# A change to a kernel

A Trainium2 kernel in raw Bass. Each change is traced through the code before it is run; then its result is given, and at the end why.

## The inputs

The reference program's inputs, by name, type and shape:

~~~text
x: float32 [16, 512, 128]
adj: int32 [16, 512, 512]
L0_gnn_W_msg: float32 [128, 128]
L0_gnn_W_upd: float32 [128, 128]
L0_gnn_bias: float32 [128]
L0_ffn_Wq_pk: float32 [128, 1024]
L0_ffn_pk_keys: float32 [2, 128, 8, 64]
L0_ffn_Wq: float32 [128, 1024]
L0_ffn_keys_table: float32 [131072, 128]
L0_ffn_values_table: float32 [131072, 128]
L0_ffn_Wo: float32 [1024, 128]
~~~

## The kernel

This version passes the check below. Parts that the changes do not touch are left out, as marked.

~~~python
from concourse import bass, mybir
from concourse.alu_op_type import AluOpType as ALU
F32 = mybir.dt.float32
BF16 = mybir.dt.bfloat16
U32 = mybir.dt.uint32
I32 = mybir.dt.int32
ACT = mybir.ActivationFunctionType
AX = mybir.AxisListType
P = 128
B, N, D = 16, 512, 128
T = N // P
H = 8
SIDES, NKEYS, DKEY = 2, 128, 64
TOPK = 16
ROWS = NKEYS * NKEYS
GH = H - 1
DENSE = H - 1
SLOTS = GH * T
TOKENS = P // TOPK
GATHERS = P // TOKENS
BANDS = 4
PER_BAND = GATHERS // BANDS
BAND = P // BANDS
HALF_PASSES = NKEYS // 2
PASSES = 2 * HALF_PASSES
CHUNK = 4
KEYS = 2 * CHUNK
CHUNKS = PASSES // CHUNK
ONE = (1, 1, 1, 1, 1)
SIX = (2, 1, 1, 1, 1)
FEW = (1, 1, 0, 0, 0)
NONE = (0, 0, 0, 0, 0)
MIDDLE = [ONE] + [FEW] * 2 + [ONE] * 12 + [FEW] * 2 + [ONE] * 11
ENDING = [SIX] + [FEW] * 2 + [SIX] * 12 + [FEW] * 2 + [SIX] * 2 + [ONE] * 6 + [NONE] * 3
OWN = {15: 0, 16: 1}
LEFT = {1: 2, 2: 3}
OWN_LAST = {15: 0, 16: 1, 25: 2, 26: 3}
PREP = {1: 0, 0: 20}
RUN = [TOPK // (i + 1) for i in range(TOPK)]
START = [sum(RUN[:i]) for i in range(TOPK)]
NCAND = sum(RUN)
GROUPS = []
# ... lines 43 to 45 left out
    else:
        GROUPS.append([_i, 1])
PAIRS = [(0, 2), (2, 2)]
FIRST_TILES = [(0, 1), (1, 1), (2, 2)]
LOWEST = -3.4e38
EPS = 1e-5
SCALE = float(D) ** -0.5
def buf(h):
    return 2 if h == GH - 1 else h % 2
def got_no(n):
    return n % 3 if n < SLOTS - 1 else 1
def got_back(n):
    return next(d for d in range(1, 6) if got_no((n - d) % SLOTS) == got_no(n))
def attend_no(b, n, left, first, last):
    dense = set(OWN_LAST if last else OWN) | (set() if first else set(LEFT))
    place = n + len([m for m in dense if m < n]) + left
    return place if first else b * (SLOTS + T) + (place - 2)
def program(nc, x, adj, w_msg, w_upd, bias, wqpk_t, keys_t, wq, table, dense, wo, out):
    def sb(name, shape, dt=F32):
        return nc.alloc_sbuf_tensor(name, shape, dt)
    def pb(name):
        return nc.alloc_psum_tensor(name, [P, 512], F32)
    sem = nc.alloc_semaphore
    tab = [sb(f"tab{i}", [P, KEYS, 2 * D]) for i in range(2)]
    wqpk_sb = tab[0][0:DKEY, :, :].rearrange("p a d -> p (a d)")
    keys_sb = tab[1][0:DKEY, :, :].rearrange("p a d -> p (a d)")
    w_hu = sb("w_hu", [P, 2 * D])
    bias_all = sb("bias_all", [P, D])
    w_sim = sb("w_sim", [P, H * SIDES * NKEYS])
    wq_sb = sb("wq_sb", [P, H * D])
    wo_sb = sb("wo_sb", [P, H, D])
    ident = sb("ident", [P, P])
    ident_b = sb("ident_b", [P, P], BF16)
    mask = sb("mask", [P, N])
    group_of = sb("group_of", [P, GATHERS])
    token_of = sb("token_of", [P, TOKENS])
    band_mask = sb("band_mask", [P, PER_BAND, BAND])
    iota_i = sb("iota_i", [P, NKEYS], I32)
    iota_f = sb("iota_f", [P, NKEYS])
    x_in = sb("x_in", [P, T, D])
    adj_i = sb("adj_i", [P, T, N], I32)
    adj_f = sb("adj_f", [P, T, N])
    stats = sb("stats", [P, T, 6])
    meanvar = sb("meanvar", [P, T, 2])
    var = sb("var", [P, T])
    sd = sb("sd", [P, T])
    rstd = sb("rstd", [P, T])
    rstd2 = sb("rstd2", [P, T])
    xn = sb("xn", [P, T, D])
    xnT = xn[:, :, :].rearrange("p t d -> p (t d)")
    hu = sb("hu", [P, T, 2 * D + 1])
    deg = sb("deg", [P, T])
    degpos = sb("degpos", [P, T])
    x2 = sb("x2", [P, T, D])
    upd = x2
    x2nT = sb("x2nT", [P, N])
    sim = sb("sim", [P, T, SIDES * NKEYS])
    sim_rest = sb("sim_rest", [P, 2 * SIDES, NKEYS])
    top_v = sb("top_v", [P, T, SIDES, TOPK])
    top_i = sb("top_i", [P, T, SIDES, TOPK], U32)
    top_f = sb("top_f", [P, T, SIDES, TOPK])
    cand = sb("cand", [P, T, NCAND])
    cand_rest = sb("cand_rest", [P, T, NCAND])
    best = sb("best", [P, T, TOPK])
    place = sb("place", [P, T, TOPK], U32)
    onehot = sb("onehot", [P, 2, TOPK, NCAND])
    gap = sb("gap", [P, T, TOPK])
    wexp = sb("wexp", [P, T, TOPK])
    wsum = sb("wsum", [P, T])
    rows = sb("rows", [P, T * GATHERS], U32)
    spread = sb("spread", [P, T, GATHERS, BAND])
    chosen = sb("chosen", [P, 2, 2, TOPK])
    lifted = sb("lifted", [P, 2, 2, TOKENS, TOPK])
    qT = [sb(f"qT{i}", [P, N]) for i in range(3)]
    got = [sb(f"got{i}", [P, GATHERS, 2 * D]) for i in range(3)]
    kv = sb("kv", [P, T, 2 * D])
    keyT = sb("keyT", [P, N])
    neg = sb("neg", [P, N])
    neg_max = sb("neg_max", [P, 1])
    prob = sb("prob", [P, N])
    prob_sum = sb("prob_sum", [P, 1])
    prob_inv = sb("prob_inv", [P, 1])
    probT = sb("probT", [P, N])
    headT = sb("headT", [P, P])
    acc = sb("acc", [P, T, D])
    fin = sb("fin", [P, T, D])
    sim_d = sb("sim_d", [P, T, SIDES * NKEYS])
    top_v_d = sb("top_v_d", [P, 2, SIDES, TOPK])
    top_i_d = sb("top_i_d", [P, 2, SIDES, TOPK], U32)
    top_f_d = sb("top_f_d", [P, 2, SIDES, TOPK])
    cand_d = sb("cand_d", [P, 2, NCAND])
    rest_d = sb("rest_d", [P, 2, NCAND])
    left_d = sb("left_d", [P, 2, NCAND])
    taken_d = sb("taken_d", [P, 2, NCAND])
    best_d = sb("best_d", [P, 2, TOPK])
    gap_d = sb("gap_d", [P, 2, TOPK])
    wexp_d = sb("wexp_d", [P, 2, TOPK])
    z_inv = sb("z_inv", [P, T])
    put = sb("put", [P, 2, SIDES, TOPK])
    hits = sb("hits", [P, TOPK, NKEYS], BF16)
    count_sb = sb("count_sb", [P, 2, NKEYS])
    rank1 = sb("rank1", [P, T, NKEYS])
    shift1 = sb("shift1", [P, T, NKEYS])
    expo = [sb(f"expo{i}", [P, 4, NKEYS]) for i in range(2)]
    wide = [sb(f"wide{i}", [P, 4, NKEYS]) for i in range(2)]
    wideT = [sb(f"wideT{i}", [P, 4 * P]) for i in range(2)]
    kv_d = sb("kv_d", [P, T, 2 * D])
    keyT_d = sb("keyT_d", [P, N])
    qT_d = sb("qT_d", [P, N])
    front_ps = [pb("front_ps0"), pb("front_ps1")]
    comb_ps = pb("comb_ps")
    score_ps = pb("score_ps")
    probT_ps = pb("probT_ps")
# ... lines 159 to 163 left out
    headT_ps = score_ps[:, 0:P]
    moved_ps = score_ps[:, 256:256 + 4 * GATHERS].rearrange("p (q g) -> p q g", q=4)
    sum_ps = comb_ps[:, 256:512].rearrange("p (i k) -> p i k", i=2)
    in_token_ps = const_ps[:, 0:TOKENS]
    iota_ps = const_ps[:, 16:16 + NCAND]
    cand_row = const_ps[:, 128:128 + 2 * NCAND].rearrange("p (t c) -> p t c", t=2)
# ... lines 170 to 182 left out
    gap_ready, wexp_ready, rows_ready = sem("gap_ready"), sem("wexp_ready"), sem("rows_ready")
    lifted_ready, moved_ready, spread_ready = sem("lifted_ready"), sem("moved_ready"), sem("spread_ready")
    gathered = [sem(f"gathered{t}") for t in range(T)]
    gathered_end = [sem(f"gathered_end{i}") for i in range(PER_BAND)]
    combined, kv_copied = sem("combined"), sem("kv_copied")
    keyT_ready, keyT_copied = sem("keyT_ready"), sem("keyT_copied")
# ... lines 189 to 201 left out
    chain = sem("chain")
    held = sem("held")
    def past(n):
        return max(n, 0) if isinstance(n, int) else n
    def schedule(eng, first, batch):
        first()
        batch(0, first=True)
        with eng.Fori(1, B - 1) as b:
            batch(b)
        batch(B - 1, last=True)
# ... lines 212 to 215 left out
        def load_x(b):
            sp.dma_start(x_in[:, :, :], x[b].rearrange("(t p) d -> p t d", p=P)).then_inc(x_loaded, 16)
        def load_adj(b):
            sp.dma_start(adj_i[:, :, :], adj[b].rearrange("(t p) j -> p t j", p=P)).then_inc(adj_loaded, 16)
        def store(b):
            sp.wait_ge(fin_ready, (b + 1) * T)
            sp.dma_start(out[b].rearrange("(t p) d -> p t d", p=P), fin[:, :, :]).then_inc(out_stored, 16)
            sp.wait_ge(out_stored, (b + 1) * 16)
            sp.sem_inc(fin_free, 1)
        def load_chunk(b, c, first=False):
            if not (first and c < 2):
                sp.wait_ge(dense_done, b * PASSES + (c - 1) * CHUNK)
            k = (c % (CHUNKS // 2)) * KEYS
            sp.dma_start(tab[c % 2][:, :, :], dense[:, k:k + KEYS, :]).then_inc(tab_loaded[c % 2], 16)
# ... lines 230 to 255 left out
    def _(pool):
# ... lines 257 to 264 left out
        def first():
            pass
        def batch(b, first=False, last=False):
            for n in range(SLOTS):
# ... lines 269 to 272 left out
                if not (first and n < 3):
                    pool.wait_ge(combined, slot - (got_back(n) - 1))
                    pool.sem_inc(held, 1)
                for c in range(PER_BAND):
                    for g in range(c, GATHERS, PER_BAND):
                        pool.indirect_dma_start(
                            out=got[got_no(n)][:, g, :], out_offset=None, in_=table,
                            in_offset=bass.IndirectOffsetOnAxis(
                                ap=rows[:, t * GATHERS + g:t * GATHERS + g + 1], axis=0),
                        ).then_inc(gathered_end[c] if last and n == SLOTS - 1 else gathered[t], 16)
        schedule(pool, first, batch)
    @block.tensor
    def _(pe):
        def fold():
            pe.wait_ge(keys_loaded, 2 * 16)
            for g in range(SIDES * H // 4):
                if g >= 2:
                    pe.wait_ge(fold_copied, g - 1)
                for j in range(4):
                    c = (g * 4 + j) * P
                    last = pe.matmul(fold_ps[g % 2][:, j * P:(j + 1) * P], wqpk_sb[:, c:c + P],
                                     keys_sb[:, c:c + P], start=True, stop=True)
                last.then_inc(fold_ready, 1)
            pe.wait_ge(fold_copied, SIDES * H // 4)
        def transpose_xn(m):
            pe.wait_ge(xn_ready, m + 1)
            for t in range(T):
                last = pe.transpose(front_ps[0][:, t * P:(t + 1) * P], xn[:, t, :], ident[:, :])
            last.then_inc(xnT_ready, 1)
        def gnn_hu(b):
            pe.wait_ge(xnT_copied, b * 2 + 1)
            for i in range(2):
                for t in (2 * i, 2 * i + 1):
                    last = pe.matmul(front_ps[1 - i][:, (t % 2) * 2 * D:(t % 2 + 1) * 2 * D],
                                     xnT[:, t * P:(t + 1) * P], w_hu[:, :], start=True, stop=True)
                last.then_inc(hu_ready, 1)
        def gnn_msg(b):
            pe.wait_ge(adj_cast, b + 1)
            pe.wait_ge(hu_copied, b * 2 + 2)
            for i in range(2):
                for t in (2 * i, 2 * i + 1):
                    for j in range(T):
                        last = pe.matmul(front_ps[1 - i][:, (t % 2) * 2 * D:(t % 2) * 2 * D + D + 1],
                                         adj_f[:, j, t * P:(t + 1) * P], hu[:, j, 0:D + 1],
                                         start=(j == 0), stop=(j == T - 1))
                last.then_inc(msg_ready, 1)
        def front(b, h, last=False):
            f = b * GH + h
            if h == 0:
                pe.wait_ge(xnT_copied, b * 2 + 2)
# ... lines 323 to 341 left out
        def front_dense(b, half, f):
            pe.wait_ge(sim_copied, f * 2 + 2)
            pe.wait_ge(xnT_copied, b * 2 + 2)
            for t in (2 * half, 2 * half + 1):
                last = pe.matmul(front_ps[1][:, (t % 2) * 256:(t % 2 + 1) * 256], x2nT[:, t * P:(t + 1) * P],
                                 w_sim[:, DENSE * 256:(DENSE + 1) * 256], start=True, stop=True)
            last.then_inc(sim_d_ready, 1)
        def query_dense(b):
            pe.wait_ge(q_copied, b * GH + 2)
            pe.matmul(front_ps[0][:, :], wq_sb[:, DENSE * D:(DENSE + 1) * D], x2nT[:, :], start=True,
                      stop=True).then_inc(q_d_ready, 1)
        def add_hits(b, half, g):
            m = b * 8 + (half * 4 + g)
            pe.wait_ge(hits_ready, m + 1)
            pe.wait_ge(sum_taken, m)
            for a in range(TOPK):
                mm = pe.matmul(sum_ps[:, g % 2, :], ident_b[:, :], hits[:, a, :], start=(a == 0),
                               stop=(a == TOPK - 1))
            mm.then_inc(sum_ready, 1)
        def move(m, t0, nt):
            pe.wait_ge(lifted_ready, m + (t0 + nt))
            for q in range(2):
                for u in range(nt):
                    mm = pe.matmul(moved_ps[:, 2 * q + u, :], lifted[:, u, q, :, :].rearrange("p e r -> p (e r)"),
                                   group_of[:, :], start=True, stop=True)
            mm.then_inc(moved_ready, nt)
        def turn(b, k):
            m = b * PASSES + k
            pe.wait_ge(wide_ready, m + 1)
            pe.wait_ge(wideT_copied, m)
            for q in range(4):
                mm = pe.transpose(wideT_ps[:, q * P:(q + 1) * P], wide[k % 2][:, q, :], ident[:, :])
            mm.then_inc(wideT_ready, 1)
        def multiply(b, k):
            m = b * PASSES + k
# ... lines 377 to 383 left out
            for u in range(2):
                for v in range(2):
                    mm = pe.matmul(dense_ps[:, v * 2 * D:(v + 1) * 2 * D],
                                   wideT[k % 2][:, (2 * u + v) * P:(2 * u + v + 1) * P],
                                   tab[(k // CHUNK) % 2][:, (2 * k + u) % KEYS, :],
                                   start=(r == 0 and u == 0 and v == 0), stop=(r == HALF_PASSES - 1 and u == 1),
                                   skip_group_check=True)
            mm.then_inc(dense_done, 1)
        def passes(b, k0, count, first):
            for k in range(k0, k0 + count):
                if k >= 2:
                    multiply(b, k - 2)
                elif not first:
                    multiply(b - 1, PASSES + k - 2)
                turn(b, k)
            return k0 + count
        def key_transpose(a, t, src, copied, done):
            pe.wait_ge(copied, done)
            pe.wait_ge(added, a)
            pe.transpose(keyT_ps, src[:, t, 0:D], ident[:, :]).then_inc(keyT_ready, 1)
        def scores(a, t, queries, keys):
            pe.wait_ge(keyT_copied, a + 1)
            pe.matmul(score_ps[:, 0:(t + 1) * P], queries[:, t * P:(t + 1) * P], keys[:, 0:(t + 1) * P],
                      start=True, stop=True).then_inc(scored, 1)
        def prob_transpose(a, t):
            pe.wait_ge(prob_ready, a + 1)
            for j in range(t + 1):
                last = pe.transpose(probT_ps[:, j * P:(j + 1) * P], prob[:, j * P:(j + 1) * P], ident[:, :])
            last.then_inc(probT_ready, 1)
        def values(a, t, src):
            pe.wait_ge(probT_copied, a + 1)
            for j in range(t + 1):
                last = pe.matmul(headT_ps, src[:, j, D:2 * D], probT[:, j * P:(j + 1) * P],
                                 start=(j == 0), stop=(j == t))
            last.then_inc(headT_ready, 1)
        def project(a, h):
            pe.wait_ge(headT_copied, a + 1)
            pe.matmul(proj_ps, headT[:, :], wo_sb[:, h, :], start=True, stop=True).then_inc(projected, 1)
        def first():
# ... lines 423 to 439 left out
            for t, nt in FIRST_TILES:
                if t:
                    pe.wait_ge(rows_ready, t)
                    pe.wait_ge(spread_ready, t)
                move(0, t, nt)
            front_dense(0, 0, 0)
            for g in range(4):
                add_hits(0, 0, g)
        def batch(b, first=False, last=False):
            plan = ENDING if last else MIDDLE
            k = 0
            for n in range(SLOTS):
                h, t = n // T, n % T
                slot, s = b * SLOTS + n, b * GH + h
                w = plan[n]
                if t == 0:
                    if h < GH - 1:
                        front(b, h + 1, last)
                    elif not last:
                        front(b + 1, 0)
                    if h == 0:
                        front_dense(b, 1, b * GH + 1)
                    if h == GH - 2 and not last:
                        pe.wait_ge(q_copied, b * GH + GH)
                        transpose_xn(b * 2 + 3)
                        front_dense(b + 1, 0, b * GH + (GH - 1))
                if n == 3:
                    query_dense(b)
                if last and n == SLOTS - 3:
                    multiply(b, PASSES - 2)
                    multiply(b, PASSES - 1)
                end = last and n == SLOTS - 1
                if not end:
                    pe.wait_ge(gathered[t], s * (GATHERS * 16) + GATHERS * 16)
                pe.wait_ge(spread_ready, s * T + (T if t >= 2 else 2))
                pe.wait_ge(kv_copied, slot)
                sums = 4 + min(4, max(0, n - PREP[1] - 3)) + (0 if last else min(4, max(0, n - PREP[0] - 3)))
                pe.wait_ge(sum_taken, b * 8 + sums)
                for c in range(PER_BAND):
                    if end:
                        pe.wait_ge(gathered_end[c], BANDS * 16)
                    for j in range(BANDS):
                        g = j * PER_BAND + c
                        mm = pe.matmul(comb_ps[j * BAND:(j + 1) * BAND, 0:2 * D], spread[:, t, g, :],
                                       got[got_no(n)][:, g, :], start=(c == 0), stop=(c == PER_BAND - 1))
                mm.then_inc(combined, 1)
                a = attend_no(b, n, 0, first, last)
                k = passes(b, k, w[0], first)
                if n == 11 and not last:
                    pe.wait_ge(q_copied, b * GH + 4)
                    transpose_xn(b * 2 + 2)
                if n == 13 and not last:
                    pe.wait_ge(q_copied, b * GH + 5)
                    gnn_hu(b + 1)
                if n == 14 and not last:
                    gnn_msg(b + 1)
                key_transpose(a, t, kv, kv_copied, slot + 1)
                k = passes(b, k, w[1], first)
                if t == 0:
                    pe.wait_ge(q_copied, s + 1)
                if t == 2 and not (last and h == GH - 1):
                    pe.wait_ge(spread_ready, (s + 1) * T + 2)
                    pe.wait_ge(rows_ready, (s + 1) * T + 2)
                if t == 0:
                    pe.wait_ge(spread_ready, s * T + T)
                    pe.wait_ge(rows_ready, s * T + T)
                scores(a, t, qT[buf(h)], keyT)
                k = passes(b, k, w[2], first)
                k = passes(b, k, w[3], first)
                prob_transpose(a, t)
                k = passes(b, k, w[4], first)
                if PREP[1] + 3 <= n <= PREP[1] + 6:
                    add_hits(b, 1, n - PREP[1] - 3)
                if PREP[0] + 3 <= n <= PREP[0] + 6 and not last:
                    add_hits(b + 1, 0, n - PREP[0] - 3)
                values(a, t, kv)
                project(a, h)
                tile, of = None, b
                if n in (OWN_LAST if last else OWN):
                    tile = (OWN_LAST if last else OWN)[n]
                elif n in LEFT and not first:
                    tile, of = LEFT[n], b - 1
                if tile is not None:
# ... lines 523 to 529 left out
                    project(a, DENSE)
                if t in (1, 3) and not (last and h == GH - 1):
                    move((s + 1) * T, *PAIRS[t // 2])
        schedule(pe, first, batch)
    @block.scalar
    def _(act):
        def copy(dst, src, scale=1.0):
            return act.activation(dst, src, ACT.Copy, scale=scale)
        def fold():
            for g in range(SIDES * H // 4):
                act.wait_ge(fold_ready, g + 1)
                copy(w_sim[:, g * 512:(g + 1) * 512], fold_ps[g % 2][:, :]).then_inc(fold_copied, 1)
        def root(m):
            act.wait_ge(var_ready, m + 1)
            act.activation(sd[:, :], var[:, :], ACT.Sqrt).then_inc(sd_ready, 1)
        def gnn_xnT(b):
            act.wait_ge(xnT_ready, b * 2 + 1)
            copy(xnT, front_ps[0][:, :]).then_inc(xnT_copied, 1)
        def gnn_adj(b):
            act.wait_ge(adj_loaded, b * 16 + 16)
            copy(adj_f[:, :, :], adj_i[:, :, :]).then_inc(adj_cast, 1)
        def gnn_hu(b):
            for i in range(2):
                act.wait_ge(hu_ready, b * 2 + i + 1)
                ps = front_ps[1 - i][:, :].rearrange("p (t c) -> p t c", t=2)
                copy(hu[:, 2 * i:2 * i + 2, 0:D], ps[:, :, 0:D])
                copy(hu[:, 2 * i:2 * i + 2, D + 1:], ps[:, :, D:2 * D]).then_inc(hu_copied, 1)
        def gnn_out(b):
            act.wait_ge(xnT_ready, b * 2 + 2)
            copy(x2nT[:, :], front_ps[0][:, :]).then_inc(xnT_copied, 1)
        def front(b, h):
            f = b * GH + h
            for i in range(2):
                act.wait_ge(sim_ready, f * 2 + i + 1)
                act.wait_ge(sim_used, past(f * T + (2 * i - 2)))
                copy(sim[:, 2 * i:2 * i + 2, :], front_ps[i][:, :]).then_inc(sim_copied, 1)
            act.wait_ge(q_ready, f + 1)
            copy(qT[buf(h)][:, :], front_ps[0][:, :], scale=SCALE).then_inc(q_copied, 1)
        def front_dense(b, half):
            act.wait_ge(sim_d_ready, b * 2 + (half + 1))
            copy(sim_d[:, 2 * half:2 * half + 2, :], front_ps[1][:, :]).then_inc(sim_d_copied, 1)
        def query_dense(b):
            act.wait_ge(q_d_ready, b + 1)
            copy(qT_d[:, :], front_ps[0][:, :], scale=SCALE).then_inc(q_d_copied, 1)
        def weights(m, t, nt):
            act.wait_ge(gap_ready, m + (t + nt))
            act.activation(wexp[:, t:t + nt, :], gap[:, t:t + nt, :], ACT.Exp).then_inc(wexp_ready, nt)
        def weights_dense(b, half):
            act.wait_ge(gap_d_ready, b * 2 + (half + 1))
            act.activation(wexp_d[:, :, :], gap_d[:, :, :], ACT.Exp).then_inc(wexp_d_ready, 1)
# ... lines 580 to 591 left out
        def take_wideT(b, k):
            m = b * PASSES + k
            act.wait_ge(wideT_ready, m + 1)
            act.wait_ge(dense_done, past(m - 1))
            copy(wideT[k % 2][:, :], wideT_ps[:, :]).then_inc(wideT_copied, 1)
        def take_dense(b, half):
            act.wait_ge(dense_done, b * PASSES + (half + 1) * HALF_PASSES)
            act.wait_ge(z_ready, b * 2 + (half + 1))
            for v in range(2):
                t = 2 * half + v
                copy(kv_d[:, t, :], dense_ps[:, v * 2 * D:(v + 1) * 2 * D],
                     scale=z_inv[:, t:t + 1]).then_inc(kv_d_copied, 1)
        def passes(b, k0, count, first, last):
            for k in range(k0, k0 + count):
                if k == HALF_PASSES + 2:
                    take_dense(b, 0)
                if k == 2 and not first:
                    take_dense(b - 1, 1)
                if k:
                    take_wideT(b, k - 1)
                elif not first:
                    take_wideT(b - 1, PASSES - 1)
                if k + 2 < PASSES:
                    raise_(b, k + 2)
                elif not last:
                    raise_(b + 1, k + 2 - PASSES)
            return k0 + count
        def take_keyT(a, t, keys):
            act.wait_ge(keyT_ready, a + 1)
            copy(keys[:, t * P:(t + 1) * P], keyT_ps).then_inc(keyT_copied, 1)
        def exponent(a, t):
            act.wait_ge(neg_ready, a + 1)
            act.activation(prob[:, 0:(t + 1) * P], neg[:, 0:(t + 1) * P], ACT.Exp, bias=neg_max[:, :],
                           scale=-1.0, accum_out=prob_sum[:, :]).then_inc(prob_ready, 1)
        def take_probT(a, t):
            act.wait_ge(probT_ready, a + 1)
            copy(probT[:, 0:(t + 1) * P], probT_ps[:, 0:(t + 1) * P]).then_inc(probT_copied, 1)
        def take_headT(a):
            act.wait_ge(headT_ready, a + 1)
            copy(headT[:, :], headT_ps).then_inc(headT_copied, 1)
        def first():
# ... lines 633 to 641 left out
            for t, nt in FIRST_TILES:
                weights(0, t, nt)
            front_dense(0, 0)
            weights_dense(0, 0)
            raise_(0, 0)
            raise_(0, 1)
        def batch(b, first=False, last=False):
            plan = ENDING if last else MIDDLE
            k = 0
            for n in range(SLOTS):
                h, t = n // T, n % T
                slot, s = b * SLOTS + n, b * GH + h
                w = plan[n]
                if t == 0:
                    if h < GH - 1:
                        front(b, h + 1)
                    elif not last:
                        front(b + 1, 0)
                    if h == 0:
                        front_dense(b, 1)
                    if h == GH - 2 and not last:
                        gnn_out(b + 1)
                        front_dense(b + 1, 0)
                if n == 3:
                    query_dense(b)
                if last and n == SLOTS - 3:
                    take_wideT(b, PASSES - 1)
                    take_dense(b, 1)
                half, of_d, o = None, b, n - PREP[1]
                if o <= 6:
                    half = 1
                elif n >= PREP[0] and not last:
                    half, of_d, o = 0, b + 1, n - PREP[0]
                a = attend_no(b, n, 0, first, last)
                k = passes(b, k, w[0], first, last)
                act.wait_ge(combined, slot + 1)
                copy(kv[:, t, :], comb_ps[:, 0:2 * D]).then_inc(kv_copied, 1)
                k = passes(b, k, w[1], first, last)
                take_keyT(a, t, keyT)
                if n == 9 and not last:
                    root(b * 2 + 2)
                if n == 11 and not last:
                    gnn_xnT(b + 1)
                if n == 12 and not last:
                    gnn_adj(b + 1)
                if n == 13 and not last:
                    gnn_hu(b + 1)
                if n == 17 and not last:
                    root(b * 2 + 3)
                k = passes(b, k, w[2], first, last)
                if t in (1, 3) and not (last and h == GH - 1):
                    weights((s + 1) * T, *PAIRS[t // 2])
                if half is not None and o == 2:
                    weights_dense(of_d, half)
                exponent(a, t)
                k = passes(b, k, w[3], first, last)
                take_probT(a, t)
                k = passes(b, k, w[4], first, last)
                take_headT(a)
                tile = None
                if n in (OWN_LAST if last else OWN):
                    tile = (OWN_LAST if last else OWN)[n]
                elif n in LEFT and not first:
                    tile = LEFT[n]
                if tile is not None:
                    a = attend_no(b, n, 1, first, last)
                    take_keyT(a, tile, keyT_d)
                    exponent(a, tile)
                    take_probT(a, tile)
                    take_headT(a)
        schedule(act, first, batch)
    @block.vector
    def _(dve):
        count = [0]
        def link(instruction):
            instruction.then_inc(chain, 1)
            count[0] += 1
            return count[0]
        def after(n):
            dve.wait_ge(chain, n)
        def restart():
            after(count[0])
            dve.sem_clear(chain)
            count[0] = 0
        def setup():
            dve.wait_ge(consts, 3)
            link(dve.tensor_reduce(token_of[:, :], ident[:, :].rearrange("p (e r) -> p e r", r=TOPK), AX.X, ALU.add))
            link(dve.tensor_reduce(group_of[:, :], ident[:, :].rearrange("p (g e) -> p g e", e=TOKENS), AX.X, ALU.add))
            link(dve.tensor_reduce(in_token_ps, ident[:, :].rearrange("p (g e) -> p e g", e=TOKENS), AX.X, ALU.add))
            link(dve.tensor_copy(ident_b[:, :], ident[:, :]))
            link(dve.tensor_copy(iota_f[:, :], iota_i[:, :]))
            c = link(dve.memset(band_mask[:, :, :], 0.0))
            after(c)
            for i in range(PER_BAND):
                link(dve.tensor_copy(band_mask[:, i, i * TOKENS:(i + 1) * TOKENS], token_of[:, :]))
            for u in range(2):
                link(dve.tensor_scalar(put[:, u, 1, :], iota_f[:, 0:TOPK], -1.0, float(TOPK), ALU.mult, ALU.add))
            link(dve.tensor_copy(iota_ps, iota_i[:, 0:NCAND]))
            after(link(dve.memset(hu[:, :, D:D + 1], 1.0)))
            dve.sem_inc(ones_ready, 1)
            restart()
        def norm_stats(src):
            for t in range(T):
                a = link(dve.bn_stats(stats[:, t, :], src[:, t, :]))
            for t in range(T):
                after(a - T + 1 + t)
                c = link(dve.bn_aggr(meanvar[:, t, :], stats[:, t, :]))
            after(c)
            dve.tensor_scalar(var[:, :], meanvar[:, :, 1], EPS, None, ALU.add).then_inc(var_ready, 1)
        def norm_scale(src, m):
            dve.wait_ge(sd_ready, m + 1)
            dve.sem_inc(held, 1)
            after(link(dve.reciprocal(rstd[:, :], sd[:, :])))
            after(link(dve.tensor_tensor(rstd2[:, :], rstd[:, :], rstd[:, :], ALU.mult)))
            after(link(dve.tensor_tensor(rstd2[:, :], rstd2[:, :], var[:, :], ALU.mult)))
            after(link(dve.tensor_scalar(rstd2[:, :], rstd2[:, :], -0.5, 1.5, ALU.mult, ALU.add)))
            after(link(dve.tensor_tensor(rstd[:, :], rstd[:, :], rstd2[:, :], ALU.mult)))
            for t in range(T):
                a = link(dve.tensor_scalar(xn[:, t, :], src[:, t, :], meanvar[:, t, 0:1], rstd[:, t:t + 1],
                                           ALU.subtract, ALU.mult))
            after(a)
            dve.sem_inc(xn_ready, 1)
        def gnn_in(b):
            dve.wait_ge(x_loaded, b * 16 + 16)
            dve.sem_inc(held, 1)
            norm_stats(x_in)
        def gnn_msg(b, first_batch=False):
            for i in range(2):
                dve.wait_ge(msg_ready, b * 2 + i + 1)
                dve.sem_inc(held, 1)
                ps = front_ps[1 - i][:, :].rearrange("p (t c) -> p t c", t=2)
# ... lines 773 to 776 left out
                after(link(dve.reciprocal(d, d)))
                after(link(dve.tensor_tensor(d, d, g, ALU.mult)))
                for t in (2 * i, 2 * i + 1):
                    a = link(dve.scalar_tensor_tensor(upd[:, t, :], ps[:, t % 2, 0:D], deg[:, t:t + 1],
                                                      hu[:, t, D + 1:], ALU.mult, ALU.add))
            after(a)
            after(link(dve.tensor_tensor(upd[:, :, :], upd[:, :, :],
                                         bias_all[:, :].unsqueeze(1).broadcast_to([P, T, D]), ALU.add)))
            after(link(dve.scalar_tensor_tensor(x2[:, :, :], upd[:, :, :], 0.0, x_in[:, :, :], ALU.max, ALU.add)))
            dve.sem_inc(x_used, 1)
# ... lines 787 to 803 left out
        def rank(f, t0, nt, phase):
            if phase == 0:
                dve.wait_ge(sim_copied, f * 2 + (t0 // 2 + 1))
                dve.sem_inc(held, 1)
            top_sixteen(phase, [(sim[:, t0 + u, p * NKEYS:(p + 1) * NKEYS], sim_rest[:, 2 * u + p, :],
                                 top_v[:, t0 + u, p, :], top_i[:, t0 + u, p, :])
                                for u in range(nt) for p in range(SIDES)])
            if phase == 4:
                after(count[0])
                dve.sem_inc(sim_used, nt)
        def rank_dense(b, half, phase):
            if phase == 0:
                dve.wait_ge(sim_d_copied, b * 2 + (half + 1))
                dve.sem_inc(held, 1)
            top_sixteen(phase, [(sim_d[:, 2 * half + u, p * NKEYS:(p + 1) * NKEYS], sim_rest[:, 2 * u + p, :],
                                 top_v_d[:, u, p, :], top_i_d[:, u, p, :])
                                for u in range(2) for p in range(SIDES)])
            if phase == 4:
                after(count[0])
        def pair_up(dst, side0, side1, nt):
            for g, n in GROUPS:
                w = RUN[g]
                o = dst[:, :, START[g]:START[g] + n * w].rearrange("p t (a w) -> p t a w", a=n)
                link(dve.tensor_tensor(o, side0[:, :, g:g + n].unsqueeze(3).broadcast_to([P, nt, n, w]),
                                       side1[:, :, 0:w].unsqueeze(2).broadcast_to([P, nt, n, w]), ALU.add))
        def pairs_of(t0, nt):
            these = slice(t0, t0 + nt)
            link(dve.tensor_copy(top_f[:, these, 0, :], top_i[:, these, 0, :]))
            c = link(dve.tensor_scalar(top_f[:, these, 1, :], top_i[:, these, 1, :], float(NKEYS), None, ALU.mult))
            pair_up(cand[:, these, :], top_v[:, these, 0, :], top_v[:, these, 1, :], nt)
            after(c)
            pair_up(cand_row[:, 0:nt, :], top_f[:, these, 0, :], top_f[:, these, 1, :], nt)
            after(count[0])
        def best_of(t0, nt):
            these = slice(t0, t0 + nt)
            for phase in range(5):
                top_sixteen(phase, [(cand[:, t, :], cand_rest[:, t, :], best[:, t, :], place[:, t, :])
                                    for t in range(t0, t0 + nt)])
            dve.tensor_tensor(gap[:, these, :], best[:, these, :], best[:, these, 0:1].broadcast_to([P, nt, TOPK]),
                              ALU.subtract).then_inc(gap_ready, nt)
            after(count[0])
        def one_hot(t0, nt):
            m = nt * TOPK
            after(link(dve.tensor_tensor(
                onehot[:, 0:nt, :, :].rearrange("p t k c -> p (t k) c"),
                place[:, t0:t0 + nt, :].rearrange("p t k -> p (t k)").unsqueeze(2).broadcast_to([P, m, NCAND]),
                iota_ps.unsqueeze(1).broadcast_to([P, m, NCAND]), ALU.is_equal)))
        def hot_rows(nt):
            hot = onehot[:, 0:nt, :, :]
            after(link(dve.tensor_tensor(hot, hot,
                                         cand_row[:, 0:nt, :].unsqueeze(2).broadcast_to([P, nt, TOPK, NCAND]),
                                         ALU.mult)))
        def sum_rows(nt):
            link(dve.tensor_reduce(chosen[:, 0:nt, 0, :], onehot[:, 0:nt, :, :], AX.X, ALU.add))
        def lift(m, t0, nt):
            these = slice(t0, t0 + nt)
            dve.wait_ge(wexp_ready, m + (t0 + nt))
            dve.sem_inc(held, 1)
            after(link(dve.tensor_reduce(wsum[:, these], wexp[:, these, :], AX.X, ALU.add)))
            after(link(dve.reciprocal(wsum[:, these], wsum[:, these])))
            after(link(dve.tensor_tensor(chosen[:, 0:nt, 1, :], wexp[:, these, :],
                                         wsum[:, these].unsqueeze(2).broadcast_to([P, nt, TOPK]), ALU.mult)))
            dve.tensor_tensor(lifted[:, 0:nt, :, :, :].rearrange("p u q e r -> p (u q) e r"),
                              in_token_ps.unsqueeze(1).unsqueeze(3).broadcast_to([P, 2 * nt, TOKENS, TOPK]),
                              chosen[:, 0:nt, :, :].rearrange("p u q r -> p (u q) r").unsqueeze(2).broadcast_to(
                                  [P, 2 * nt, TOKENS, TOPK]), ALU.mult).then_inc(lifted_ready, nt)
        def take_moved(m, t0, nt, h):
            dve.wait_ge(moved_ready, m + (t0 + nt))
            dve.sem_inc(held, 1)
            dve.tensor_scalar(rows[:, t0 * GATHERS:(t0 + nt) * GATHERS].rearrange("p (u g) -> p u g", u=nt),
                              moved_ps[:, 0:nt, :], float(h * ROWS), None, ALU.add).then_inc(rows_ready, nt)
            dve.tensor_tensor(
                spread[:, t0:t0 + nt, :, :].rearrange("p t (j c) m -> p (t j) c m", j=BANDS),
                band_mask[:, :, :].unsqueeze(1).broadcast_to([P, nt * BANDS, PER_BAND, BAND]),
                moved_ps[:, 2:2 + nt, :].rearrange("p u (j c) -> p (u j) c", j=BANDS).unsqueeze(3).broadcast_to(
                    [P, nt * BANDS, PER_BAND, BAND]), ALU.mult).then_inc(spread_ready, nt)
        def pairs_dense(b):
            link(dve.tensor_copy(top_f_d[:, :, :, :], top_i_d[:, :, :, :]))
            pair_up(cand_d, top_v_d[:, :, 0, :], top_v_d[:, :, 1, :], 2)
            after(count[0])
        def best_dense(half, part):
            for u in range(2):
                v = best_d[:, u, :]
                if part == 0:
                    after(link(dve.max(v[:, 0:8], cand_d[:, u, :])))
                    link(dve.match_replace(rest_d[:, u, :], v[:, 0:8], cand_d[:, u, :], LOWEST))
                if part == 1:
                    after(link(dve.max(v[:, 8:16], rest_d[:, u, :])))
                    link(dve.match_replace(left_d[:, u, :], v[:, 8:16], rest_d[:, u, :], LOWEST))
            after(count[0])
            if part == 1:
                dve.tensor_tensor(gap_d[:, :, :], best_d[:, :, :], best_d[:, :, 0:1].broadcast_to([P, 2, TOPK]),
                                  ALU.subtract).then_inc(gap_d_ready, 1)
                for u in range(2):
                    a = link(dve.tensor_scalar(shift1[:, 2 * half + u, :], sim_d[:, 2 * half + u, NKEYS:],
                                               best_d[:, u, 0:1], None, ALU.subtract))
                after(a)
                dve.sem_inc(shift_ready, 1)
        def count_dense():
            after(link(dve.tensor_scalar(taken_d[:, :, :], left_d[:, :, :], LOWEST, None, ALU.is_equal)))
            for g, n in GROUPS:
                w = RUN[g]
                src = taken_d[:, :, START[g]:START[g] + n * w]
                if w == 1:
                    link(dve.tensor_copy(put[:, :, 0, g:g + n], src))
                else:
                    link(dve.tensor_reduce(put[:, :, 0, g:g + n], src.rearrange("p t (a w) -> p t a w", a=n),
                                           AX.X, ALU.add))
            after(count[0])
        def hit(b, half, g, part):
            u, side = g // 2, 1 - g % 2
            for a in range(part * 4, part * 4 + 4):
                last = dve.tensor_scalar(hits[:, a, :], iota_f[:, :], top_f_d[:, u, side, a:a + 1],
                                         put[:, u, side, a:a + 1], ALU.is_equal, ALU.mult)
                last = link(last) if a < TOPK - 1 else last
            if part == 3:
                last.then_inc(hits_ready, 1)
        def norm_dense(b, half):
            these = slice(2 * half, 2 * half + 2)
            dve.wait_ge(wexp_d_ready, b * 2 + (half + 1))
            dve.sem_inc(held, 1)
            after(link(dve.tensor_reduce(z_inv[:, these], wexp_d[:, :, :], AX.X, ALU.add)))
            after(link(dve.reciprocal(z_inv[:, these], z_inv[:, these])))
            dve.sem_inc(z_ready, 1)
        def take_sum(b, half, g):
# ... lines 929 to 931 left out
            if side:
                a = link(dve.tensor_scalar(rank1[:, 2 * half + u, :], sum_ps[:, g % 2, :], -1.0, float(TOPK),
                                           ALU.mult, ALU.add))
            else:
                a = link(dve.tensor_copy(count_sb[:, u, :], sum_ps[:, g % 2, :]))
            after(a)
            dve.sem_inc(sum_taken, 1)
        def weigh(b, k):
# ... lines 940 to 945 left out
            for u in range(2):
                for v in range(2):
                    key = (2 * k + u) % NKEYS
                    last = dve.scalar_tensor_tensor(
                        wide[k % 2][:, 2 * u + v, :], count_ps[:, v, :], rank1[:, 2 * half + v, key:key + 1],
                        expo[k % 2][:, 2 * u + v, :], ALU.is_gt, ALU.mult)
            last.then_inc(wide_ready, 1)
        def passes(b, k0, count_, last):
            for k in range(k0, k0 + count_):
                if k + 1 < PASSES:
                    weigh(b, k + 1)
                elif not last:
                    weigh(b + 1, 0)
            return k0 + count_
        def negate(a, t):
            dve.wait_ge(scored, a + 1)
            dve.sem_inc(held, 1)
            n = (t + 1) * P
            dve.tensor_tensor_reduce(out=neg[:, 0:n], in0=score_ps[:, 0:n], in1=mask[:, N - n:N], scale=-1.0,
                                     scalar=-LOWEST, op0=ALU.add, op1=ALU.min,
                                     accum_out=neg_max[:, :]).then_inc(neg_ready, 1)
        def add(a, t, b, finish, renew):
# ... lines 968 to 974 left out
            c = link(dve.scalar_tensor_tensor((fin if finish else acc)[:, t, :], proj_ps, prob_inv[:, :],
                                              acc[:, t, :], ALU.mult, ALU.add))
            after(c)
            if finish:
# ... lines 979 to 982 left out
        def first():
# ... lines 984 to 988 left out
            for t, nt in FIRST_TILES:
                for phase in range(5):
                    rank(0, t, nt, phase)
                pairs_of(t, nt)
                best_of(t, nt)
                one_hot(t, nt)
                hot_rows(nt)
                sum_rows(nt)
                lift(0, t, nt)
                take_moved(0, t, nt, 0)
            for phase in range(5):
                rank_dense(0, 0, phase)
            pairs_dense(0)
            best_dense(0, 0)
            best_dense(0, 1)
            count_dense()
            norm_dense(0, 0)
            for g in range(4):
                for part in range(4):
                    hit(0, 0, g, part)
                take_sum(0, 0, g)
            weigh(0, 0)
            restart()
        def batch(b, first=False, last=False):
            plan = ENDING if last else MIDDLE
            k = 0
            for n in range(SLOTS):
                h, t = n // T, n % T
                s = b * GH + h
                w = plan[n]
                more = not (last and h == GH - 1)
                m = (s + 1) * T
                t0, nt = PAIRS[t // 2]
                half, of_d, o = None, b, n - PREP[1]
                if o <= 6:
                    half = 1
                elif n >= PREP[0] and not last:
                    half, of_d, o = 0, b + 1, n - PREP[0]
                def hit_part(part):
                    if half is not None and 3 <= o <= 6:
                        hit(of_d, half, o - 3, part)
                a = attend_no(b, n, 0, first, last)
                k = passes(b, k, w[0], last)
                hit_part(0)
                if more and t % 2 == 0:
                    rank(s + 1, t0, nt, 0)
                    rank(s + 1, t0, nt, 1)
                if more and t % 2 == 1:
                    pairs_of(t0, nt)
                if half is not None and o == 1:
                    rank_dense(of_d, half, 3)
                if half is not None and o == 2:
                    best_dense(half, 0)
                k = passes(b, k, w[1], last)
                hit_part(1)
                if more and t % 2 == 0:
                    rank(s + 1, t0, nt, 2)
                if more and t % 2 == 1:
                    best_of(t0, nt)
                if half is not None and o == 1:
                    rank_dense(of_d, half, 4)
                if half is not None and o == 2:
                    best_dense(half, 1)
                if n == 8 and not last:
                    gnn_in(b + 1)
                if n == 15 and not last:
                    gnn_msg(b + 1)
                if n == 16 and not last:
                    norm_stats(x2)
                k = passes(b, k, w[2], last)
                negate(a, t)
                hit_part(2)
                if more and t % 2 == 0:
                    rank(s + 1, t0, nt, 3)
                if more and t % 2 == 1:
                    one_hot(t0, nt)
                if half is not None and o == 0:
                    rank_dense(of_d, half, 0)
                if half is not None and o == 1:
                    pairs_dense(of_d)
                if half is not None and o == 2:
                    count_dense()
                if half is not None and o == 3:
                    norm_dense(of_d, half)
                if n == 10 and not last:
                    norm_scale(x_in, b * 2 + 2)
                if n == 18 and not last:
                    norm_scale(x2, b * 2 + 3)
                k = passes(b, k, w[3], last)
                hit_part(3)
                if more and t % 2 == 0:
                    rank(s + 1, t0, nt, 4)
                if more and t % 2 == 1:
                    hot_rows(nt)
                if half is not None and o == 0:
                    rank_dense(of_d, half, 1)
                k = passes(b, k, w[4], last)
                if more and t % 2 == 1:
                    sum_rows(nt)
                    lift(m, t0, nt)
                if half is not None and o == 0:
                    rank_dense(of_d, half, 2)
                if half is not None and 3 <= o <= 6:
                    take_sum(of_d, half, o - 3)
                final = h == GH - 1 and (last or t < 2)
                add(a, t, b, final, final and not last)
                tile, of = None, b
                if n in (OWN_LAST if last else OWN):
                    tile = (OWN_LAST if last else OWN)[n]
                elif n in LEFT and not first:
                    tile, of = LEFT[n], b - 1
                if tile is not None:
                    a = attend_no(b, n, 1, first, last)
                    negate(a, tile)
                    left = n in LEFT
                    add(a, tile, of, left, left)
                if t in (1, 3) and more:
                    dve.wait_ge(combined, s * T + (t + 1))
                    take_moved(m, t0, nt, h + 1 if h < GH - 1 else 0)
                if t == T - 1:
                    restart()
        schedule(dve, first, batch)
    block_ctx.__exit__(None, None, None)
def kernel(x, adj, L0_gnn_W_msg, L0_gnn_W_upd, L0_gnn_bias, L0_ffn_Wq_pk, L0_ffn_pk_keys, L0_ffn_Wq,
           L0_ffn_keys_table, L0_ffn_values_table, L0_ffn_Wo):
    import numpy as np
    import concourse.bacc as bacc
    from concourse.bass_utils import run_bass_kernel_spmd as run
    c = np.ascontiguousarray
    wqpk = np.asarray(L0_ffn_Wq_pk).reshape(D, SIDES, H, DKEY)
    keys = np.asarray(L0_ffn_pk_keys)
    table = np.concatenate([np.asarray(L0_ffn_keys_table), np.asarray(L0_ffn_values_table)], axis=1)
    arrays = {
        "x": c(x), "adj": c(adj), "w_msg": c(L0_gnn_W_msg), "w_upd": c(L0_gnn_W_upd), "bias": c(L0_gnn_bias),
        "wqpk_t": c(wqpk.transpose(3, 2, 1, 0).reshape(DKEY, H * SIDES * D)),
        "keys_t": c(keys.transpose(3, 2, 0, 1).reshape(DKEY, H * SIDES * NKEYS)),
        "wq": c(L0_ffn_Wq),
        "table": c(table[:GH * ROWS]),
        "dense": c(table[DENSE * ROWS:].reshape(NKEYS, NKEYS, 2 * D).transpose(1, 0, 2)),
        "wo": c(L0_ffn_Wo),
    }
    nc = bacc.Bacc("TRN2", target_bir_lowering=False, num_devices=1)
    args = [nc.dram_tensor(f"in_{n}", a.shape, mybir.dt.from_np(a.dtype), kind="ExternalInput").ap()
            for n, a in arrays.items()]
    out = nc.dram_tensor("out", (B, N, D), F32, kind="ExternalOutput").ap()
# ... lines 1134 to 1137 left out
~~~

## The check

Each version is built for the chip and then run in the instruction-level simulator with its race detector on. The run must end, and the outputs must be finite and agree with the reference within bounds. A version can fail by a data race, a semaphore race, a deadlock, NaN or inf, wrong values, a read of memory that it has not written, or a refusal by the build. The simulator fills memory that was never written with NaN and refuses most reads of bytes that still belong to an earlier tile.

## Change 1, to the kernel above

~~~diff
--- before.py
+++ after.py
@@ -79,7 +79,6 @@
     mask = sb("mask", [P, N])
     group_of = sb("group_of", [P, GATHERS])
     token_of = sb("token_of", [P, TOKENS])
-    band_mask = sb("band_mask", [P, PER_BAND, BAND])
     iota_i = sb("iota_i", [P, NKEYS], I32)
     iota_f = sb("iota_f", [P, NKEYS])
     x_in = sb("x_in", [P, T, D])
@@ -113,7 +112,9 @@
     wexp = sb("wexp", [P, T, TOPK])
     wsum = sb("wsum", [P, T])
     rows = sb("rows", [P, T * GATHERS], U32)
-    spread = sb("spread", [P, T, GATHERS, BAND])
+    spread = sb("spread", [P, T * BANDS, PER_BAND * (BAND + TOKENS)])
+    spread_w = spread[:, :, 0:PER_BAND * BAND].rearrange("p b (c m) -> p b c m", c=PER_BAND)
+    spread_d = spread[:, :, :].rearrange("p b (c m) -> p b c m", c=PER_BAND)[:, :, :, 0:TOKENS]
     chosen = sb("chosen", [P, 2, 2, TOPK])
     lifted = sb("lifted", [P, 2, 2, TOKENS, TOPK])
     qT = [sb(f"qT{i}", [P, N]) for i in range(3)]
@@ -480,7 +481,7 @@
                         pe.wait_ge(gathered_end[c], BANDS * 16)
                     for j in range(BANDS):
                         g = j * PER_BAND + c
-                        mm = pe.matmul(comb_ps[j * BAND:(j + 1) * BAND, 0:2 * D], spread[:, t, g, :],
+                        mm = pe.matmul(comb_ps[j * BAND:(j + 1) * BAND, 0:2 * D], spread_w[:, t * BANDS + j, c, :],
                                        got[got_no(n)][:, g, :], start=(c == 0), stop=(c == PER_BAND - 1))
                 mm.then_inc(combined, 1)
                 a = attend_no(b, n, 0, first, last)
@@ -678,6 +679,8 @@
                 copy(kv[:, t, :], comb_ps[:, 0:2 * D]).then_inc(kv_copied, 1)
                 k = passes(b, k, w[1], first, last)
                 take_keyT(a, t, keyT)
+                if t in (1, 3) and not (last and h == GH - 1):
+                    weights((s + 1) * T, *PAIRS[t // 2])
                 if n == 9 and not last:
                     root(b * 2 + 2)
                 if n == 11 and not last:
@@ -689,8 +692,6 @@
                 if n == 17 and not last:
                     root(b * 2 + 3)
                 k = passes(b, k, w[2], first, last)
-                if t in (1, 3) and not (last and h == GH - 1):
-                    weights((s + 1) * T, *PAIRS[t // 2])
                 if half is not None and o == 2:
                     weights_dense(of_d, half)
                 exponent(a, t)
@@ -730,10 +731,7 @@
             link(dve.tensor_reduce(in_token_ps, ident[:, :].rearrange("p (g e) -> p e g", e=TOKENS), AX.X, ALU.add))
             link(dve.tensor_copy(ident_b[:, :], ident[:, :]))
             link(dve.tensor_copy(iota_f[:, :], iota_i[:, :]))
-            c = link(dve.memset(band_mask[:, :, :], 0.0))
-            after(c)
-            for i in range(PER_BAND):
-                link(dve.tensor_copy(band_mask[:, i, i * TOKENS:(i + 1) * TOKENS], token_of[:, :]))
+            link(dve.memset(spread[:, :, :], 0.0))
             for u in range(2):
                 link(dve.tensor_scalar(put[:, u, 1, :], iota_f[:, 0:TOPK], -1.0, float(TOPK), ALU.mult, ALU.add))
             link(dve.tensor_copy(iota_ps, iota_i[:, 0:NCAND]))
@@ -873,10 +871,10 @@
             dve.tensor_scalar(rows[:, t0 * GATHERS:(t0 + nt) * GATHERS].rearrange("p (u g) -> p u g", u=nt),
                               moved_ps[:, 0:nt, :], float(h * ROWS), None, ALU.add).then_inc(rows_ready, nt)
             dve.tensor_tensor(
-                spread[:, t0:t0 + nt, :, :].rearrange("p t (j c) m -> p (t j) c m", j=BANDS),
-                band_mask[:, :, :].unsqueeze(1).broadcast_to([P, nt * BANDS, PER_BAND, BAND]),
+                spread_d[:, t0 * BANDS:(t0 + nt) * BANDS, :, :],
+                token_of[:, :].unsqueeze(1).unsqueeze(2).broadcast_to([P, nt * BANDS, PER_BAND, TOKENS]),
                 moved_ps[:, 2:2 + nt, :].rearrange("p u (j c) -> p (u j) c", j=BANDS).unsqueeze(3).broadcast_to(
-                    [P, nt * BANDS, PER_BAND, BAND]), ALU.mult).then_inc(spread_ready, nt)
+                    [P, nt * BANDS, PER_BAND, TOKENS]), ALU.mult).then_inc(spread_ready, nt)
         def pairs_dense(b):
             link(dve.tensor_copy(top_f_d[:, :, :, :], top_i_d[:, :, :, :]))
             pair_up(cand_d, top_v_d[:, :, 0, :], top_v_d[:, :, 1, :], 2)
@@ -1034,7 +1032,7 @@
                     rank(s + 1, t0, nt, 0)
                     rank(s + 1, t0, nt, 1)
                 if more and t % 2 == 1:
-                    pairs_of(t0, nt)
+                    best_of(t0, nt)
                 if half is not None and o == 1:
                     rank_dense(of_d, half, 3)
                 if half is not None and o == 2:
@@ -1044,7 +1042,7 @@
                 if more and t % 2 == 0:
                     rank(s + 1, t0, nt, 2)
                 if more and t % 2 == 1:
-                    best_of(t0, nt)
+                    one_hot(t0, nt)
                 if half is not None and o == 1:
                     rank_dense(of_d, half, 4)
                 if half is not None and o == 2:
@@ -1061,7 +1059,7 @@
                 if more and t % 2 == 0:
                     rank(s + 1, t0, nt, 3)
                 if more and t % 2 == 1:
-                    one_hot(t0, nt)
+                    hot_rows(nt)
                 if half is not None and o == 0:
                     rank_dense(of_d, half, 0)
                 if half is not None and o == 1:
@@ -1079,13 +1077,13 @@
                 if more and t % 2 == 0:
                     rank(s + 1, t0, nt, 4)
                 if more and t % 2 == 1:
-                    hot_rows(nt)
+                    sum_rows(nt)
+                    lift(m, t0, nt)
                 if half is not None and o == 0:
                     rank_dense(of_d, half, 1)
                 k = passes(b, k, w[4], last)
-                if more and t % 2 == 1:
-                    sum_rows(nt)
-                    lift(m, t0, nt)
+                if more and t % 2 == 0:
+                    pairs_of(t0, nt)
                 if half is not None and o == 0:
                     rank_dense(of_d, half, 2)
                 if half is not None and 3 <= o <= 6:
~~~

### Trace

1. The diff, hunk by hunk.
   - `band_mask` is no longer allocated.
   - `spread` becomes [P, 16, 160], with views `spread_w` and `spread_d`.
   - The combine matmul reads `spread_w[:, t * BANDS + j, c, :]`.
   - On ScalarE, `weights` moves from after `passes(w[2])` to just after `take_keyT`.
   - In `setup`, the `band_mask` memset, its `after(c)` and four copies go; a memset of `spread` comes in.
   - `take_moved` writes `spread_d` from `token_of`.
   - On VectorE, `best_of`, `one_hot`, `hot_rows` and `sum_rows`/`lift` each move one stage earlier in odd slots. `pairs_of` moves to the end of even slots.

2. Layout. TOKENS = 8, BAND = 32, PER_BAND = 4, so a row of `spread` has 4 * 40 = 160 elements. `spread_d` block c starts at 40c and has 8 elements. `spread_w` block c starts at 32c, so the written place inside it is m = 8c to 8c+7. That is where the old mask held `token_of` (`i * TOKENS:(i + 1) * TOKENS`). For c = 3, elements 120 to 127 lie inside 0:128. The remaining elements of `spread_w` are the zeros of the memset and are never overwritten. The layout is equivalent.

3. Shapes and operands. For nt = 2 the output is [P, 8, 4, 8] with steps 160, 40, 1. `token_of` is broadcast to that shape. `moved_ps` merges (u j) at a step of 4 because u steps 16. Index `t * BANDS + j` equals row (u j) offset by `t0 * BANDS`. One tensor input comes from PSUM and one from SBUF, so the rule of the Trainium skill's PSUM page, at most one PSUM tensor input for a VectorE instruction, is kept. The matmul's stationary operand is [128, 32], unit step.

4. Space. `spread` goes from 8192 to 10240 bytes per partition and `band_mask` gives back 512, so growth is 1536. The printed SBUF allocations sum to about 204156 bytes before and 205692 after, against about 212992 usable. That leaves over 7 KB.

5. Does ScalarE's earlier `weights` deadlock? It waits `gap_ready` at `m + (t + nt)`, now raised by `best_of` after VectorE's `passes(w[0])`. That pass is `weigh(k + 1)`, whose exponentials ScalarE raised in pass k-1 (`raise_(b, k + 2)`). ScalarE then needs `combined` and `keyT_ready`, which depend on the earlier slot's `added` and on nothing from this slot's `lift`. In slot n = 9, `weights` precedes `root`, but `best_of` does not need `sd_ready`. In n = 15, `gnn_msg` follows `best_of` on VectorE. VectorE's `lift` at w[3] waits `wexp_ready`, which ScalarE raises before its own w[2]. No cycle is visible.

6. Does `pairs_of` in even slots read finished data? It follows `rank(..., 4)`, which closes with `after(count[0])`. PAIRS[t // 2] is the same for t = 0 and 1, and for 2 and 3. `cand_row` is shared between pairs, yet the preceding pair's `hot_rows` ended with `after` in an earlier slot. `restart()` comes only at t = 3, never between a pair's `pairs_of` and `best_of`. `rank_dense` phase 2 uses `sim_rest`, which `pairs_of` does not touch.

7. Reuse of `gap`, `wexp`, `chosen`, `lifted`. The next `best_of` on the same tiles comes after `lift` waited `wexp_ready`, so ScalarE's read of `gap` has ended. The next `sum_rows` comes after `take_moved` waited `moved_ready`, so `chosen` and `lifted` are free. `take_moved` still waits `combined` at `s * T + (t + 1)` before overwriting `spread`. All closed.

8. Who fills `token_of` and the zeros before the first `take_moved`? Both are linked in `setup`, and its `restart()` waits for the full chain before `first()` goes on. Closed.

9. What else did the removed `after(c)` cover? The old order in `setup` was:
   - `link(dve.tensor_copy(iota_f[:, :], iota_i[:, :]))`, chain value 5;
   - `c = link(dve.memset(band_mask...))`, chain value 6;
   - `after(c)`, a wait for chain 6;
   - the copies;
   - then `dve.tensor_scalar(put[:, u, 1, :], iota_f[:, 0:TOPK], -1.0, ...)`.

   The wait for 6 made the `iota_f` copy complete before `put` read it. The new order is the copy (5), `link(dve.memset(spread[:, :, :], 0.0))` (6), and the first `put` instruction (7), with no `after` between them. The next wait is `after(link(dve.memset(hu[:, :, D:D + 1], 1.0)))`, which follows both `put` instructions.

10. Does anything else order the write of `iota_f` with that read? The only earlier wait is `consts` >= 3, which orders the other engines' constants and not this engine's copy. Program order on VectorE remains. The Trainium skill's VectorE page states that the pipeline drain does not make a same-engine read after write safe, and that a semaphore is the cure; it also reports that one intervening VectorE operation removed the stale read as measured. The memset of 2560 elements stands between, so stale values are unlikely on the chip. The race detector, however, asks for an ordering, and a memset is not one.

11. Is that how this kernel is written throughout? `pairs_of` takes `c` from the second `top_f` write, issues the whole `pair_up` of `cand`, and still calls `after(c)` before reading `top_f`. `norm_stats` waits `after(a - T + 1 + t)` for each tile though other instructions lie between. Thus dependencies across intervening operations are waited for explicitly. The `iota_f` to `put` pair is now the exception. It occurs once, in `setup`, ahead of every batch. The later readers of `iota_f` in `hit` come after `restart()`.

12. Weighing. The new `spread` views, the memory total and the shifted pipeline stages all close. The certain fault is in `setup`: a VectorE write of `iota_f` and a VectorE read of it with no semaphore wait, because `after(c)` went away with the mask. It lies on every schedule and is met before anything else. Values would probably still be right thanks to the intervening memset, so the forecast is a report from the race detector rather than wrong numbers. The residual doubt is whether the detector accepts same-engine order.

Verdict before the run: it fails with a data race (chance of passing: 12 in 100).

### Result

The version failed with a data race.

~~~text
RaceCondition: Single-core race (core 0)
READ(iota_f) without proper synchronization with prior op WRITE(iota_f) which is DVE instruction #5, but this READ is only synchronized with DVE instructions through #0.
Prior Instruction I-18801 : DVE TensorCopy out=[dt.float32@iota_f_set:[[128, 128], [1, 128]]] in=[dt.int32@iota_i_set:[[128, 128], [1, 128]]]  update:S[chain]++1
Current Instruction I-18803 : DVE TensorScalarPtr out=[dt.float32@put_set+16:[[64, 128], [1, 16]]] in=[dt.float32@iota_f_set:[[128, 128], [1, 16]], -1, 16] op0=AluOpType.mult reverse0=False op1=AluOpType.add reverse1=False apply_transpose=False is_tensor_scalar_addr=False is_scalar_tensor_tensor=False is_tensor_tensor_scan=False negate_second_output=False  update:S[chain]++1
~~~

## Trying a fix

Step 9 found it. DVE instruction #5 is the `iota_f` copy, I-18801; I-18803 is the first `put` instruction, synchronized only through #0. The removed `after(c)` had covered the pair. The repair waits for the copy's chain value before `put` reads `iota_f`.

~~~diff
--- before.py
+++ after.py
@@ -731,6 +731,7 @@
             link(dve.tensor_reduce(in_token_ps, ident[:, :].rearrange("p (g e) -> p e g", e=TOKENS), AX.X, ALU.add))
             link(dve.tensor_copy(ident_b[:, :], ident[:, :]))
-            link(dve.tensor_copy(iota_f[:, :], iota_i[:, :]))
+            c = link(dve.tensor_copy(iota_f[:, :], iota_i[:, :]))
             link(dve.memset(spread[:, :, :], 0.0))
+            after(c)
             for u in range(2):
                 link(dve.tensor_scalar(put[:, u, 1, :], iota_f[:, 0:TOPK], -1.0, float(TOPK), ALU.mult, ALU.add))
~~~

The wait for chain value 5 covers the copy, and the memset's later increment is on the same engine, as `pair_up` increments are in `pairs_of`. No increment or byte is added. `restart()` still closes the memset and `token_of`. The moved stages close in printed code. What remains is a second fault in them, perhaps through the left-out PSUM placements, since `pairs_of` now writes `cand_row` at another time; that risk looks small. Chance of passing: 88 in 100.

The patched version passed the check.

The run confirms that the wait ends the reported race and that the simulator finds no other fault; the version was not run on a chip. The patch cures the fault: it waits for the first five linked instructions, of which the `iota_f` copy is the last, and does not wait for the memset. `after(c)` directly behind the copy would also do. The forecast's "close in printed code" overreaches, since `pairs_of` and `best_of` rest on the left-out lines of `top_sixteen`.

## Why change 1 failed

The rule that decides the case is the check's: a VectorE read of what an earlier VectorE instruction wrote needs a semaphore wait that covers that write, or an explicit drain. Before the change, the wait written for the `band_mask` copies protected `iota_f` as well. The Trainium skill's VectorE page grants the drain no such safety; the stale read it reports gone with one intervening instruction is a measurement, so a chip would likely read correct values here.

The trace in hindsight. The forecast was right, and step 9 decided it; its chain values 5, 6 and 7 recount correctly. The byte sums of step 4, 204156 and 205692, also recount.

One side remark in step 6 is false: "`restart()` comes only at t = 3". `setup` and `first` call it too; neither call falls between a pair's `pairs_of` and `best_of`, so the closure stands.

The result settles the doubt of step 12: for this VectorE write and read the detector does not accept same-engine program order, even with a memset between. The patched version keeps the new layout and the shifted stages, and its pass agrees with steps 2 to 8. Step 6 touches `top_sixteen`, and step 5 `raise_` and `weigh`, whose lines are left out in whole or in part.

To carry over. When a block is deleted together with its semaphore wait, list every earlier read and write which the wait also covered, and check that each later VectorE, ScalarE or GpSimd compute access that conflicts with one of them is still ordered after it by some wait or an explicit drain.
